# A change to a kernel

A Trainium2 kernel in raw Bass. Each change is traced through the code before it is run; then its result is given, and at the end why.

## The inputs

From the reference program:

~~~python
kernel_name = 'mk_metaformer_d2_conv_nhwc768_r4_f30307'
~~~

The reference program's inputs, by name, type and shape:

~~~text
x: float32 [4, 32, 32, 192]
L0_conv_qkv_w: float32 [576, 192]
L0_conv_qkv_b: float32 [576]
L0_conv_proj_w: float32 [192, 192]
L0_conv_proj_b: float32 [192]
L0_conv_rel_pos_h: float32 [63, 16]
L0_conv_rel_pos_w: float32 [63, 16]
L0_ffn_gate_w: float32 [8, 192]
L0_ffn_gate_bank: float32 [8, 192, 384]
L0_ffn_up_bank: float32 [8, 192, 384]
L0_ffn_down_bank: float32 [8, 384, 192]
L1_conv_qkv_w: float32 [576, 192]
L1_conv_qkv_b: float32 [576]
L1_conv_proj_w: float32 [192, 192]
L1_conv_proj_b: float32 [192]
L1_conv_rel_pos_h: float32 [63, 16]
L1_conv_rel_pos_w: float32 [63, 16]
L1_ffn_ln1_g: float32 [192]
L1_ffn_ln1_b: float32 [192]
L1_ffn_in_w: float32 [576, 192]
L1_ffn_in_b: float32 [576]
L1_ffn_out_w: float32 [192, 192]
L1_ffn_out_b: float32 [192]
L1_ffn_mlp_w1: float32 [192, 768]
L1_ffn_mlp_b1: float32 [768]
L1_ffn_mlp_w2: float32 [768, 192]
L1_ffn_mlp_b2: float32 [192]
L1_ffn_ln2_g: float32 [192]
L1_ffn_ln2_b: float32 [192]
L1_ffn_gate_w: float32 [4, 192]
L1_ffn_gate_b: float32 [4]
L1_ffn_exp_w1: float32 [4, 192, 768]
L1_ffn_exp_b1: float32 [4, 768]
L1_ffn_exp_w2: float32 [4, 768, 192]
L1_ffn_exp_b2: float32 [4, 192]
~~~

## The kernel

This version passes the check below. Parts that the changes do not touch are left out, as marked.

~~~python
from contextlib import ExitStack
import numpy as np
import concourse.bass as bass
from concourse import mybir
F32 = mybir.dt.float32
F16 = mybir.dt.float16
U32 = mybir.dt.uint32
ALU = mybir.AluOpType
ACT = mybir.ActivationFunctionType
AX = mybir.AxisListType
B, SIDE, C, NH, HD = 4, 32, 192, 12, 16
L = SIDE * SIDE
T = B * L
P = 128
TILES = T // P
CHUNK = 512
C0, C1 = P, C - P
GROUPS = 3
GH = NH // GROUPS
GW = GH * HD
KT = L // P
QSIDE = SIDE // 2
Q = QSIDE * QSIDE
PAIRS = B * NH // 2
RING = 3
HALF, HALVES = C // 2, 2 * B
R_REL = 0
R_QK = 64
R_MAX = 96
R_LOW = 97
R_END = R_LOW + HD
# ... lines 32 to 34 left out
class Pool:
# ... lines 36 to 39 left out
    def __exit__(self, *what):
        if what[0] is None:
# ... lines 42 to 63 left out
def layer_norm(nc, name, src, eps, stats, turned_to, ident, gain=None, shift=None, parts=None, inner=None, direct=False):
    with Pool(nc, name) as m:
# ... lines 66 to 74 left out
        with nc.Block() as block:
            @block.vector
            def _(dve):
# ... lines 78 to 95 left out
                if inner is not None:
# ... lines 97 to 109 left out
                if direct:
                    xa_hi, xa_lo, xb = parts
                    def low(n):
                        u, cols = n % 2, slice(n * CHUNK, (n + 1) * CHUNK)
# ... lines 114 to 138 left out
                if parts is not None:
# ... lines 140 to 150 left out
            def _(act):
                for turn in range(1 if inner is None else 2):
                    act.wait_ge(s_chain, MOMENTS * turn + VAR)
                    act.activation(std[:, :], var[:, :], ACT.Sqrt).then_inc(s_std, 1)
                if direct:
                    for n in range(TILES // 4):
                        act.wait_ge(s_turned, n + 3)
                        u, cols = n % 2, slice(n * CHUNK, (n + 1) * CHUNK)
# ... lines 159 to 161 left out
                with act.Fori(0, TILES // 8) as it:
                    for u in range(2):
                        act.wait_ge(s_turned, it * 2 + (u + 3))
                        cols = ts(it * 2 + u, CHUNK)
                        for k, (tile, n) in enumerate(((t0[u], C0), (t1[u], C1))):
                            scale = 1.0 if gain is None else gain[0:n, k:k + 1]
                            bias = 0.0 if shift is None else shift[0:n, k:k + 1]
                            act.activation(turned_to[k][0:n, cols], tile[0:n, :], ACT.Identity,
                                           bias=bias, scale=scale).then_inc(s_f32, 1)
                            if parts is not None:
# ... lines 172 to 174 left out
                        if parts is not None:
# ... lines 176 to 201 left out
def qkv(nc, name, parts, vt, w, scratch, spare=None):
    rel = "rel_h" in w
# ... lines 204 to 207 left out
    with Pool(nc, name) as m:
# ... lines 209 to 221 left out
        s_qk, s_qt, s_hi, s_lo, s_st = m.sem("qk"), m.sem("qt"), m.sem("hi"), m.sem("lo"), m.sem("st")
        s_v, s_vt = m.sem("v"), m.sem("vt")
        s_rel, s_rhi, s_rlo = m.sem("rel"), m.sem("rhi"), m.sem("rlo")
        s_byx = [m.sem(f"byx{k}") for k in range(2)]
        s_rst = [[m.sem(f"rst{k}{u}") for u in range(2)] for k in range(2)]
        if rel:
# ... lines 228 to 234 left out
        vt4 = vt[:, :].rearrange("p (a k f) -> p a k f", a=PAIRS, k=KT)
# ... lines 236 to 240 left out
        def at(c, g):
            return slice(g * T + c * CHUNK, g * T + (c + 1) * CHUNK)
        def store_rel(queue, g, k, b, half, part, bufs):
            rows = scratch["rel"][k, b * NH + g * GH:b * NH + (g + 1) * GH, half, part]
            queue.dma_start(rows.rearrange("h r n -> r h n"),
                            bufs[k][g % 2][C1 * half:C1 * (half + 1), b * L:(b + 1) * L]
                            ).then_inc(s_rst[k][g % 2], 16)
        with nc.Block() as block:
            @block.sync
            def _(sp):
                sp.dma_start(raw_a[:, 0:2 * C], w["wqk"][0:C0, :]).then_inc(s_w, 16)
                sp.dma_start(raw_a[:, 2 * C:W], w["wv"][0:C0, :]).then_inc(s_w, 16)
                for half in range(2):
                    rows = slice(C1 * half, C1 * (half + 1))
                    sp.dma_start(raw_b[rows, 0:2 * C], w["wqk"][C0:C, :]).then_inc(s_w, 16)
                    sp.dma_start(raw_b[rows, 2 * C:W], w["wv"][C0:C, :]).then_inc(s_w, 16)
                sp.dma_start(bqk[:, :], w["bqk"]).then_inc(s_b, 16)
                sp.dma_start(bv[:, :], w["bv"].broadcast_to([P, C])).then_inc(s_b, 16)
                if rel:
                    for k, key in enumerate(("rel_h", "rel_w")):
                        for h in range(GH):
                            sp.dma_start(raw[k][h * HD:(h + 1) * HD, :], w[key]).then_inc(s_tab, 16)
                    sp.dma_start(own[:, :], w["own"]).then_inc(s_tab, 16)
                for b in range(B):
                    for g in range(GROUPS):
                        sp.wait_ge(s_lo, (2 * b + 1) * GROUPS + g + 1)
                        row = (b * GROUPS + g) * GH
                        for s, at_row in ((0, 0), (1, GW)):
                            for part, buf in enumerate((high, low)):
                                sp.dma_start(scratch["qk"][s, row:row + GH, part, :, :],
                                             buf[at_row:at_row + GW, g * T + b * L:g * T + (b + 1) * L]
                                             ).then_inc(s_st, 16)
                if rel:
# ... lines 274 to 280 left out
                if rel:
# ... lines 282 to 285 left out
            def _(pool):
                pool.memset(bl[C1:P, :], 0.0).then_inc(s_zero, 1)
                pool.wait_ge(s_zero, 1)
                pool.memset(scale[0:GW, :], float(HD) ** -0.5).then_inc(s_init, 1)
                pool.memset(scale[GW:P, :], 1.0).then_inc(s_init, 1)
                pool.wait_ge(s_init, 2)
                if not rel:
# ... lines 293 to 302 left out
            def _(pe):
                pe.wait_ge(s_wl, 2)
                pe.wait_ge(s_zero, 1)
                def turned(c, g):
                    cols, wide, n = slice(c * CHUNK, (c + 1) * CHUNK), slice(g * P, (g + 1) * P), c * GROUPS + g
# ... lines 308 to 315 left out
                def values(t):
                    if t >= 4:
                        pe.wait_ge(s_vt, t - 3)
                    bank, tokens = vp[t % 4][:, 0:C], slice(t * P, (t + 1) * P)
# ... lines 320 to 329 left out
                if not rel:
# ... lines 331 to 336 left out
                for g in range(GROUPS):
                    top, rest = high[:, g * T:(g + 1) * T], low[:, g * T:(g + 1) * T]
                    for k in range(2):
                        if k:
                            for part in s_byx:
                                pe.wait_ge(part, (CHUNKS - 1) * GROUPS + g + 1)
                        for qq in range(8):
# ... lines 344 to 346 left out
                            for j in range(4):
                                r = 4 * qq + j
                                reach = slice((SIDE - 1 - r) * GH, (2 * SIDE - 1 - r) * GH)
# ... lines 350 to 361 left out
            def _(dve):
# ... lines 363 to 377 left out
                for c in range(CHUNKS):
                    for j in range(4):
                        t = 4 * c + j
                        dve.wait_ge(s_v, t + 1)
                        b, kt = t // KT, t % KT
                        dve.scalar_tensor_tensor(out=vt4[:, NH // 2 * b:NH // 2 * (b + 1), kt, :],
                                                 in0=vp[t % 4][:, 0:C].rearrange("p (g f) -> p g f", f=2 * HD),
                                                 scalar=1.0 / W_SCALE,
                                                 in1=bv[:, :].rearrange("p (g f) -> p g f", f=2 * HD),
# ... lines 387 to 392 left out
                    if rel and c:
                        turn_low(c - 1)
                    if rel and c == 0:
# ... lines 396 to 401 left out
                    if rel and c == 1:
# ... lines 403 to 406 left out
                if rel:
# ... lines 408 to 415 left out
            def _(act):
# ... lines 417 to 420 left out
                for c in range(CHUNKS):
# ... lines 422 to 430 left out
                    if rel and c == 0:
# ... lines 432 to 434 left out
                        act.activation(th[1][GW:P, :], tab[1][:, :], ACT.Identity).then_inc(s_wh, 1)
                if not rel:
                    return
                for g in range(GROUPS):
                    for k in range(2):
                        old_g, old_k = (g, 0) if k else (g - 1, 1)
                        if old_g >= 0:
                            act.wait_ge(s_rhi, old_g * 16 + 8 * old_k + 8)
                        if g == 2:
                            act.wait_ge(s_rst[k][0], 256)
                        for qq in range(8):
                            n = g * 16 + 8 * k + qq
                            act.wait_ge(s_rel, n + 1)
                            src, out, _ = rel_views(rp[qq % 4], rhi[k][g % 2], rhi[k][g % 2], k, qq)
                            act.activation(out, src, ACT.Identity).then_inc(s_rhi, 1)
                            if old_g >= 0:
                                store_rel(act, old_g, old_k, qq // 2, qq % 2, 0, rhi)
                act.wait_ge(s_rhi, GROUPS * 16)
                for qq in range(8):
                    store_rel(act, GROUPS - 1, 1, qq // 2, qq % 2, 0, rhi)
def row_of(q, r):
    return q.rearrange("p (b u s y x) -> p u y b s x", b=B, u=2, s=2, y=QSIDE)[:, r // QSIDE, r % QSIDE]
def column_of(q, r):
    return q.rearrange("p (n s x y) -> p s x n y", s=2, x=QSIDE, y=QSIDE)[:, r // QSIDE, r % QSIDE]
def row_bank(bank, k, j):
    if k == 0:
        return bank[:, :].rearrange("p (b s j x) -> p j b s x", b=B, s=2, j=4)[:, j]
    return bank[:, j * P:(j + 1) * P].rearrange("p (n y) -> p n y", y=QSIDE)
def rel_views(bank, part, high, k, qq):
    half, first = qq // 4, qq % 4 * 4
    if k == 0:
        src = bank[:, :].rearrange("p (b s m) -> p b s m", b=B, s=2)
        where = [t[:, :].rearrange("p (b u s m) -> p u b s m", b=B, u=2, s=2)[
            :, half, :, :, first * QSIDE:(first + 4) * QSIDE] for t in (part, high)]
    else:
        src = bank[:, :].rearrange("p (j n y) -> p n y j", j=4, y=QSIDE)
        where = [t[:, :].rearrange("p (n s y x) -> p s n y x", s=2, y=QSIDE, x=QSIDE)[
            :, half, :, :, first:first + 4] for t in (part, high)]
    return src, where[0], where[1]
def attention(nc, name, vt, rel, scratch, hot, ident16, by_pool, res, wo, bo, stats=None, room=None, spots=None, spare=None,
# ... lines 475 to 484 stand in the diff
        osb = [m.sb(f"o{u}", CHUNK) for u in range(RING)]
        pr = [[m.sb(f"p{h}{k}", L) for k in range(2)] for h in range(2)]
        mx = m.sb("mx", 2 * KT * 2)
        m32, m16 = m.sb("m32", 2 * KT), m.sb("m16", 2 * KT, F16)
        mrow = [m.sb(f"mrow{u}", P, F16, parts=2 * KT) for u in range(RING)]
        z, rz = m.sb("z", 64, parts=HALF), m.sb("rz", 64, parts=HALF)
        num, inv = ([spare[0:HALF, k * L:(k + 1) * L] for k in range(2)] if spare is not None else
                    [m.sb(f"t{k}", L, parts=HALF)[:, :] for k in range(2)])
        xh, xl = ctx or [m.sb(f"x{k}", HALVES * L, F16, parts=HALF)[:, :] for k in range(2)]
        pw = m.sb("pw", 2 * C, parts=HALF)
        pwh, pwl = (m.sb(n, 2 * C, F16, parts=HALF) for n in ("pwh", "pwl"))
        bias = m.sb("bias", C)
        s_rz = m.sem("rz")
        by_sync = {k: m.sem(f"{k}sync") for k in ("z", "rzst", "numinv")}
        past = by_pool["past"]
        by_pool["past"] += HALVES - 1
        s_mul, s_xh, s_x = m.sem("mul"), m.sem("xh"), m.sem("x")
        s_mul7, s_xh7, s_x7 = ([m.sem(f"{n}{c}") for c in range(2)] for n in ("mullast", "xhlast", "xlast"))
        s_pw, s_pwh, s_pwl, s_bias = m.sem("pw"), m.sem("pwh"), m.sem("pwl"), m.sem("bias")
        s_y, s_add, s_bn = m.sem("y"), m.sem("add"), m.sem("bn")
        heads = scratch["o"].rearrange("a (h c r) n -> (a h) c r n", h=2, c=2)
        zheads = scratch["rz"].rearrange("(h c) n -> h (c n)", c=2)
        sps = [m.ps(f"s{h}", L) for h in range(2)]
        mps = [m.ps(f"m{k}") for k in range(3)]
        ops = m.ps("o")
        s_ones = m.sem("ones")
        s_ld = [m.sem(f"ld{u}") for u in range(RING)]
        s_lm = [m.sem(f"lm{u}") for u in range(RING)]
        s_vs, s_mm, s_mx = m.sem("vs"), m.sem("maxprod"), m.sem("maxima")
        s_chain = m.sem("chain")
        s_m16, s_row, s_qm = m.sem("m16"), m.sem("maxrow"), m.sem("qamax")
# ... lines 516 to 539 stand in the diff
                to = qa[u][:, h * versions * L:(h + 1) * versions * L]
                for part, row in ((0, R_QK), (0, R_QK + HD), (1, R_LOW)):
                    src = scratch["qk"][0, head, part, :, :].rearrange("a r n -> (a r) n").unsqueeze(1)
                    sp.dma_start(to[row:row + HD, :].rearrange("p (v n) -> p v n", v=versions),
                                 src.broadcast_to([HD, versions, L])).then_inc(s_ld[u], 16)
                for k in range(2):
                    for half in range(2):
                        row = R_REL + 2 * QSIDE * k
                        src = scratch["rel"][k, head, half].rearrange("a p r n -> (a p r) n").unsqueeze(1)
                        dst = to[row:row + 2 * QSIDE, :].rearrange("p (u s n) -> p u s n", u=2, s=2)
                        dst = dst[:, half, :, :] if k == 0 else dst[:, :, half, :]
                        sp.dma_start(dst, src.broadcast_to([2 * QSIDE, 2, L])).then_inc(s_ld[u], 16)
        def load_maxima(sp, pair, u):
            for h in range(2):
                head = bass.ds(pair * 2 + h, 1)
                base = 64 * h
                sp.dma_start(km[u][base:base + HD, :],
                             scratch["qk"][1, head, 0, :, :].rearrange("a r n -> (a r) n")).then_inc(s_lm[u], 16)
                src = scratch["qk"][0, head, 0, :, :].rearrange("a r n -> (a r) n").unsqueeze(1)
                sp.dma_start(qm[u][base:base + HD, :].rearrange("p (v n) -> p v n", v=halves),
                             src.broadcast_to([HD, halves, L])).then_inc(s_lm[u], 16)
                if not rel:
                    continue
                src = scratch["rel"][0, head, :, 0].rearrange("a v r n -> (a r) v n")
                sp.dma_start(qm[u][base + HD:base + 2 * HD, :].rearrange("p (v n) -> p v n", v=halves),
                             src).then_inc(s_lm[u], 16)
                for half in range(2):
                    row = base + (2 + half) * HD
                    src = scratch["rel"][1, head, half, 0].rearrange("a r n -> (a r) n").unsqueeze(1)
                    sp.dma_start(qm[u][row:row + QSIDE, :].rearrange("p (v n) -> p v n", v=halves),
# ... lines 570 to 575 stand in the diff
                                 mrow[u][h * KT:(h + 1) * KT, :]).then_inc(s_at[v > 0], 16)
        EARLY = 22
        ROWS = 3
        items, PLAN = [(1, n) for n in range(EARLY, MAXES)] + [(2, n) for n in range(EARLY)], []
        for step in range(1, KT + 1):
            PLAN.append([[items.pop(0) for _ in range(2)] for _ in range(2)])
            if step == ROWS + 1:
                PLAN[-1][0].insert(0, (1, "row"))
        assert not items
        USES = [item for steps in PLAN for step in steps for item in step]
        START = [(0, n) for n in range(MAXES)] + [(1, 0), (1, 1), (0, "row")] + [(1, n) for n in range(2, EARLY)]
        def free(item, pair):
            if item[1] == "row":
                return s_qm, pair + (item[0] + 1)
            return s_mx, (pair + item[0]) * MAXES + (item[1] + 1)
        def use_bank(pe, pair, pos, item, u, skip=()):
            started = pair is None
            g = pos if started else len(START) + len(USES) * u + pos
            if item[1] == "row":
                banks = (pos,)
            else:
                banks = (pos, pos + 1) if item[1] % 2 == 0 else ()
            for before in (b - 3 for b in banks):
                if started:
                    if before >= 0:
                        pe.wait_ge(*free(START[before], 0))
                else:
                    while before >= 0 and USES[before][0] in skip:
                        before -= 3
                    pe.wait_ge(*free(USES[before], pair if before >= 0 else pair - 1))
            bank, q = mps[g % 3], 0 if started else pair
            v = (u + item[0]) % RING
            if item[1] == "row":
                pe.wait_ge(s_m16, q + (item[0] + 1))
                ins = pe.matmul(bank[0:2 * KT, 0:P], m16[:, :], ident16, start=True, stop=True)
                ins.then_inc(s_row, 1)
            else:
                n = item[1]
                h, qi, c = n % 2, n // 4, n // 2 % 2
                rows = slice(64 * h, 64 * h + RANK)
                q0 = (c if rel else 0) * L + qi * P
                ins = pe.matmul(bank[:, :], qm[v][rows, q0:q0 + P], km[v][rows, c * CHUNK:(c + 1) * CHUNK],
                                start=True, stop=True)
# ... lines 619 to 634 stand in the diff
            if kt == 0:
                pe.wait_ge(s_vs, pair * 2 + 2)
                pe.wait_ge(s_o, pair + 1)
            for h in range(2):
                for c in range(2):
                    row = 32 * (2 * h + c)
                    ins = pe.matmul(ops[row:row + 32, :], vs[u][:, (h * KT + kt) * 32:(h * KT + kt + 1) * 32],
                                    pr[h][kt % 2][:, c * CHUNK:(c + 1) * CHUNK], start=kt == 0, stop=kt == KT - 1)
            ins.then_inc(s_pv, 1)
        def pe_pair(pe, turn, pair, u, skip=()):
            pos = 0
            def maxima(steps):
                nonlocal pos
                for item in steps:
                    if item[0] not in skip:
                        if item == (2, 0):
                            pe.wait_ge(s_lm[(u + 2) % RING], (turn + (u + 2) // RING + 1) * (16 * MAX_LOADS) + CONST)
                        use_bank(pe, pair, pos, item, u, skip)
                    pos += 1
            for step in range(1, KT + 1):
                if step < KT:
                    for h in range(2):
                        score(pe, pair, u, h, step)
                elif 1 not in skip:
                    pe.wait_ge(s_ld[(u + 1) % RING], (turn + (u + 1) // RING + 1) * (16 * LOADS) + CONST)
                    for h in range(2):
                        score(pe, pair + 1, (u + 1) % RING, h, 0)
                maxima(PLAN[step - 1][0])
                weigh(pe, pair, u, step - 1)
                maxima(PLAN[step - 1][1])
        def bank_of(u, item):
            return mps[(len(START) + len(USES) * u + USES.index(item)) % 3]
        def dve_max(dve, pair, n, bank):
            dve.wait_ge(s_mm, pair * MAXES + (n + 1))
            dve.tensor_reduce(mx[:, n:n + 1], bank[:, :], AX.X, ALU.max).then_inc(s_mx, 1)
            if n < MAXES - 1:
                return
            dve.wait_ge(s_mx, pair * MAXES + MAXES)
            dve.tensor_reduce(m32[:, :].rearrange("p (h q) -> p h q", h=2),
                              mx[:, :].rearrange("p (q c h) -> p h q c", c=2, h=2),
# ... lines 675 to 677 left out
        def act_row(act, pair, u, bank):
            act.wait_ge(s_row, pair + 1)
            act.activation(mrow[u][:, :], bank[0:2 * KT, 0:P], ACT.Copy).then_inc(s_qm, 1)
        def dve_pair(dve, pair, u, skip=()):
            for item in USES:
                if item[0] not in skip and item[1] != "row":
                    dve_max(dve, pair + item[0], item[1], bank_of(u, item))
        def stage_values(pool, pair, u):
            src = vt[:, ts(pair, KT * 2 * HD)].rearrange("p (k f) -> p k f", k=KT)
            for h in range(2):
                dst = vs[u][:, h * KT * 32:(h + 1) * KT * 32].rearrange("p (k f) -> p k f", k=KT)
                pool.tensor_copy(dst[:, :, 0:HD], src[:, :, h * HD:(h + 1) * HD]).then_inc(s_vs, 1)
        def sums_of(i):
            return row_sums(scratch)[bass.ds(i * (4 * RING), 4 * RING), :].rearrange("r (q n) -> r q n", n=64)
        def load_sums(queue, i, s):
            queue.dma_start(z[:, :], sums_of(i)).then_inc(s["z"], 16)
            for c in range(2):
                queue.dma_start(num[:, c * CHUNK:(c + 1) * CHUNK], heads[bass.ds(i * (2 * RING), 2 * RING), c, 0:HD, :]
                                ).then_inc(s["numinv"], 16)
        def load_inverses(queue, i, done, s, stored):
            queue.wait_ge(s_rz, done)
            queue.dma_start(scratch["rz"][bass.ds(i * (4 * RING), 4 * RING), :].rearrange("r (q n) -> r q n", n=64),
                            rz[:, :]).then_inc(s["rzst"], 16)
            queue.wait_ge(s["rzst"], stored * 16)
            queue.dma_start(inv, zheads[bass.ds(i * (2 * RING), 2 * RING), :].unsqueeze(1).broadcast_to(
                [2 * RING, HD, L])).then_inc(s["numinv"], 16)
# ... lines 704 to 706 left out
        def project(pe):
            pe.wait_ge(s_pwl, 1)
            pe.wait_ge(s_e, PAIRS * 16)
            for i in range(TILES // 2):
                b = i // (KT // 2)
                if i % (KT // 2) == 0 and b < B - 1:
                    pe.wait_ge(s_x, 2 * b + 2)
                elif b == B - 1 and i % 2 == 0:
                    pe.wait_ge(s_x, HALVES - 1)
                    pe.wait_ge(s_x7[i % (KT // 2) // 2], 1)
                if i >= 4:
                    pe.wait_ge(s_add, i - 3)
                bank = yp[i % 4]
                for t in range(2 * i, 2 * i + 2):
                    out = bank[:, t % 2 * C:(t % 2 + 1) * C]
                    for j in range(2):
                        at = slice((2 * b + j) * L + t % KT * P, (2 * b + j) * L + (t % KT + 1) * P)
                        w = slice(j * C, (j + 1) * C)
                        pe.matmul(out, xh[:, at], pwh[:, w], start=j == 0, stop=False)
                        pe.matmul(out, xh[:, at], pwl[:, w], start=False, stop=False)
                        ins = pe.matmul(out, xl[:, at], pwh[:, w], start=False, stop=j == 1)
                ins.then_inc(s_y, 1)
        def add(dve, i):
            dve.wait_ge(s_y, i + 1)
            if i % 2 == 0:
                dve.wait_ge(s_bias, i // 2 + 1)
            cols = slice(2 * i * C, 2 * (i + 1) * C)
            dve.scalar_tensor_tensor(out=res[:, cols], in0=yp[i % 4][:, 0:2 * C], scalar=1.0 / W_SCALE,
                                     in1=res[:, cols], op0=ALU.mult, op1=ALU.add).then_inc(s_add, 1)
            if i:
                moments(dve, i - 1)
        def moments(dve, i):
            if stats is None:
                return
            dve.wait_ge(s_add, i + 1)
            for t in range(2 * i, 2 * i + 2):
                dve.bn_stats(stats[:, ts(t, 6)], res[:, ts(t, C)]).then_inc(s_bn, 1)
        def scale_last(engine, c):
            cols = slice(c * CHUNK, (c + 1) * CHUNK)
            engine.wait_ge(by_sync["numinv"], 48)
            engine.tensor_tensor(num[:, cols], num[:, cols], inv[:, cols], ALU.mult).then_inc(s_mul7[c], 1)
        def low_last(engine, c):
            cols, at = slice(c * CHUNK, (c + 1) * CHUNK), slice((HALVES - 1) * L + c * CHUNK,
                                                                (HALVES - 1) * L + (c + 1) * CHUNK)
            engine.wait_ge(s_xh7[c], 1)
            engine.tensor_tensor(xl[:, at], num[:, cols], xh[:, at], ALU.subtract).then_inc(s_x7[c], 1)
        yp = [sps[k // 2][:, k % 2 * CHUNK:(k % 2 + 1) * CHUNK] for k in range(4)]
        LAST = PAIRS // RING - 1
        LATE = [()] * (RING - 2) + [(2,), (1, 2)]
        with nc.Block() as block:
            @block.sync
            def _(sp):
# ... lines 759 to 764 stand in the diff
                        sp.dma_start(ka[u][R_REL:R_QK, h * L:(h + 1) * L], hot).then_inc(s_ld[u], 16)
                    load(sp, u, u)
                def refill(it, u, last):
                    place_rows(sp, it * RING + (u - 1), (u - 1) % RING)
                    if not last:
                        load_maxima(sp, it * RING + (u + 1), (u + 1) % RING)
                    sp.wait_ge(s_s, it * (16 * RING) + 16 * (u + 1 - RING))
                    load(sp, it * RING + u, u)
                first_maxima(0)
                first_load(0)
                first_maxima(1)
                place_rows(sp, 0, 0)
                first_load(1)
                first_maxima(2)
                first_load(2)
                load_maxima(sp, RING, 0)
                place_rows(sp, 1, 1)
                with sp.Fori(1, LAST) as it:
                    for u in range(RING):
                        refill(it, u, False)
                for u in range(RING):
                    refill(LAST, u, u == RING - 1)
                place_rows(sp, PAIRS - 1, RING - 1)
                sp.wait_ge(s_x, HALVES - 1)
                for u in range(RING):
                    sp.wait_ge(s_st[u], 16 * (PAIRS // RING + 1))
                load_sums(sp, HALVES - 1, by_sync)
                load_inverses(sp, HALVES - 1, HALVES, by_sync, 1)
            @block.gpsimd
            def _(pool):
                for u in range(RING):
                    stage_values(pool, u, u)
                pool.wait_ge(s_pw, 3 * 16)
                for n in range(TILES // 4):
                    tiles = res[:, 4 * n * C:4 * (n + 1) * C].rearrange("p (t f) -> p t f", t=4)
                    pool.tensor_tensor(tiles, tiles, bias[:, :].unsqueeze(1).broadcast_to([P, 4, C]),
                                       ALU.add).then_inc(s_bias, 1)
                with pool.Fori(1, PAIRS // RING) as it:
                    for u in range(RING):
                        pool.wait_ge(s_pv, it * (KT * RING) + KT * (u + 1 - RING))
                        stage_values(pool, it * RING + u, u)
                    for u in range(RING):
                        pool.wait_ge(s_st[u], it * 16 + 16)
                    load_sums(pool, it - 1, by_pool)
                    load_inverses(pool, it - 1, it, by_pool, it + past)
                    pool.wait_ge(by_pool["numinv"], it * 48 + past * 48)
                    pool.tensor_tensor(num, num, inv, ALU.mult).then_inc(s_mul, 1)
                    pool.wait_ge(s_mul, it)
                    pool.tensor_copy(xh[:, ts(it - 1, L)], num).then_inc(s_xh, 1)
                    pool.wait_ge(s_xh, it)
                    pool.tensor_tensor(xl[:, ts(it - 1, L)], num, xh[:, ts(it - 1, L)], ALU.subtract).then_inc(s_x, 1)
                    pool.wait_ge(s_x, it)
                scale_last(pool, 1)
                low_last(pool, 1)
            @block.tensor
            def _(pe):
                pe.wait_ge(s_ones, ONES)
                pe.wait_ge(s_lm[0], 16 * MAX_LOADS + CONST)
                for pos, item in enumerate(START):
                    if item == (1, 0):
                        pe.wait_ge(s_lm[1], 16 * MAX_LOADS + CONST)
                    use_bank(pe, None, pos, item, 0)
                pe.wait_ge(s_ld[0], 16 * LOADS + CONST)
                score(pe, 0, 0, 0, 0, first=True)
                score(pe, 0, 0, 1, 0, first=True)
                with pe.Fori(0, LAST) as it:
                    for u in range(RING):
                        pe_pair(pe, it, it * RING + u, u)
                for u in range(RING):
                    pe_pair(pe, LAST, LAST * RING + u, u, LATE[u])
                project(pe)
            @block.vector
            def _(dve):
                for u in range(RING):
                    ones = vs[u][:, :].rearrange("p (k f) -> p k f", f=32)
# ... lines 840 to 847 stand in the diff
                dve.wait_ge(s_pwh, 1)
                dve.scalar_tensor_tensor(out=pwl[:, :], in0=pw[:, :], scalar=W_SCALE, in1=pwh[:, :],
                                         op0=ALU.mult, op1=ALU.subtract).then_inc(s_pwl, 1)
                for pos, item in enumerate(START):
                    if item[1] != "row":
                        dve_max(dve, item[0], item[1], mps[pos % 3])
                for u in range(RING):
                    dve_pair(dve, u, u)
                with dve.Fori(1, LAST) as it:
                    for u in range(RING):
                        if u == 1:
                            invert(dve, by_pool, it + past)
                        dve_pair(dve, it * RING + u, u)
                for u in range(RING):
                    if u == 1:
                        invert(dve, by_pool, LAST + past)
                    dve_pair(dve, LAST * RING + u, u, LATE[u])
                for i in range(TILES // 2):
                    if i == 4:
                        invert(dve, by_sync, 1)
                    if i == 8:
                        scale_last(dve, 0)
                        low_last(dve, 0)
                    add(dve, i)
                moments(dve, TILES // 2 - 1)
                dve.wait_ge(s_add, TILES // 2)
            @block.scalar
            def _(act):
                def exp(pair, kt, h):
                    act.wait_ge(s_s, pair * 16 + (2 * kt + h + 1))
                    if kt >= 2:
                        act.wait_ge(s_pv, pair * KT + (kt - 1))
                    act.activation(pr[h][kt % 2][:, :], sps[h][:, :], ACT.Exp).then_inc(s_e, 1)
                def sums(turn, pair, u):
                    act.wait_ge(s_pv, pair * KT + KT)
                    act.wait_ge(s_st[u], (turn + 1) * 16)
                    act.activation(osb[u][:, :], ops[:, :], ACT.Copy).then_inc(s_o, 1)
                def store(pair, u):
                    act.wait_ge(s_o, pair + 2)
                    act.dma_start(scratch["o"][bass.ds(pair, 1)].rearrange("a p n -> (a p) n"),
                                  osb[u][:, :]).then_inc(s_st[u], 16)
                def act_pair(turn, pair, u, first=False, last=False):
                    for kt in range(KT):
                        for h in range(2):
                            exp(pair, kt, h)
                            if kt == ROWS + 1 and h == 0 and not last:
                                act_row(act, pair + 1, (u + 1) % RING, bank_of(u, (1, "row")))
# ... lines 895 to 903 left out
                act_row(act, 0, 0, mps[START.index((0, "row")) % 3])
# ... lines 905 to 917 left out
def row_sums(scratch):
    return scratch["o"].rearrange("a (s r) n -> (a s) r n", r=32)[:, HD, :]
E8 = 8
class Gates:
    def __init__(self, m, xt, w, experts, iota, bias=None, b2=None):
# ... lines 923 to 925 left out
        self.gb = m.sb("gb", experts) if bias is not None else None
        self.b2s = m.sb("b2", experts * C) if b2 is not None else None
        self.logits, self.value, self.comb, self.scaled = (
            m.sb(n, TILES * E8) for n in ("logits", "value", "comb", "scaled"))
        self.one = m.sb("one", TILES)
# ... lines 931 to 937 left out
        self.loads = 2 + (bias is not None) + (b2 is not None)
        self.count = (4 if bias is None else 2) + 10 + 5 + (3 if bias is None else 2) + 2
        self.count += 4 * experts if b2 is not None else 0
# ... lines 941 to 946 left out
    def load(self, act):
# ... lines 948 to 950 left out
        if self.bias is not None:
            act.dma_start(self.gb[:, :], self.bias.broadcast_to([P, self.experts])).then_inc(self.s_gw, 16)
        if self.b2 is not None:
# ... lines 954 to 973 left out
    def begin(self, dve, turned, s_free):
# ... lines 975 to 979 left out
        for i in range(2):
# ... lines 981 to 983 left out
            for t in range(4):
                to, psum = dst[:, t, :, 0:self.experts], src[:, t, :, 0:self.experts]
                if self.bias is None:
# ... lines 987 to 998 left out
    def steps(self, dve, chunk, res):
# ... lines 1000 to 1007 left out
        one = self.few[:, :]
# ... lines 1009 to 1011 left out
        key = value if self.bias is None else self.cube(self.key[:, :])
        def softmax():
            link(dve.tensor_copy(self.val[:, :], self.value[:, ts(chunk, 4 * E8)]))
            if self.bias is None:
# ... lines 1016 to 1038 left out
        def weights():
            link(dve.tensor_reduce(one, picked, AX.X, ALU.add))
            if self.bias is None:
# ... lines 1042 to 1046 left out
        def biases():
            for e in range(self.experts if self.b2 is not None else 0):
# ... lines 1049 to 1057 left out
def feed_forward(nc, name, parts, room, res, blocks, mt, w_up, w_down, ident, gate_bank=None, b_up=None, gate=None,
                 b_down=None, stats=None, final=None):
    gated = gate_bank is not None
# ... lines 1061 to 1069 left out
    with Pool(nc, name) as m:
# ... lines 1071 to 1078 left out
        bu = m.sb("bu", blocks * mt) if b_up is not None else None
        bd = m.sb("bd", C) if b_down is not None else None
# ... lines 1081 to 1090 left out
        n_b = (b_up is not None) + (b_down is not None)
# ... lines 1092 to 1099 left out
        def cut(blk):
            return slice(blk * bw, (blk + 1) * bw)
        with nc.Block() as block:
            @block.sync
            def _(sp):
                if b_up is not None:
                    sp.dma_start(bu[:, :], b_up).then_inc(s_b, 16)
                if b_down is not None:
# ... lines 1108 to 1119 left out
                if final is not None:
# ... lines 1121 to 1139 left out
            def _(pe):
                def rise(it, c, blk, first):
# ... lines 1142 to 1144 left out
                    for k in range(mt):
                        pe.wait_ge(s_h32 if gated else s_hh, unit(it, c, blk, k) + 1)
                        n = (c * blocks + blk) * mt + k
                        w = slice((blk * mt + k) * P, (blk * mt + k + 1) * P)
# ... lines 1149 to 1156 left out
                def fall(it, c, blk):
# ... lines 1158 to 1160 left out
                    for t in range(4):
                        for k in range(mt):
                            w = slice((blk * mt + k) * C, (blk * mt + k + 1) * C)
                            x = slice(k * CHUNK + t * P, k * CHUNK + (t + 1) * P)
# ... lines 1165 to 1169 left out
                def one_turn(it, first):
                    last = None if first else LAST_BLOCK
                    for c in range(per_turn):
                        for blk in range(blocks):
                            rise(it, c, blk, first)
                            if last is not None:
# ... lines 1176 to 1186 left out
            def _(act):
# ... lines 1188 to 1204 left out
                def one_turn(it, first):
                    last = None if first else LAST_UNIT
                    for c in range(per_turn):
                        for blk in range(blocks):
# ... lines 1209 to 1213 left out
                            for k in range(mt):
# ... lines 1215 to 1217 left out
                                if gated:
# ... lines 1219 to 1221 left out
                                    if last is not None:
# ... lines 1223 to 1244 left out
            def _(dve):
                def split_low(blk):
# ... lines 1247 to 1252 left out
                    cols = slice(blk * mt * C, (blk + 1) * mt * C)
                    dve.scalar_tensor_tensor(out=dl[:, cols], in0=raw_d[blk % 2][:, :], scalar=W_SCALE,
                                             in1=dh[:, cols], op0=ALU.mult, op1=ALU.subtract).then_inc(s_wl, 1)
                def low_part(it, c, blk, k):
# ... lines 1257 to 1260 left out
                    cols = slice(k * CHUNK, (k + 1) * CHUNK)
                    dve.tensor_tensor(hl[q % 2][:, cols], h32[:, i * CHUNK:(i + 1) * CHUNK], hh[q % 2][:, cols],
                                      ALU.subtract).then_inc(s_hl, 1)
                def collect(it, c, blk):
# ... lines 1265 to 1267 left out
                    for t in range(4):
# ... lines 1269 to 1271 left out
                        if gates is None:
# ... lines 1273 to 1280 left out
                def finish(chunk):
                    if final is not None:
                        cols = ts(chunk, 4 * C)
                        dve.tensor_tensor(res[:, cols], res[:, cols], final[0][:, cols], ALU.add).then_inc(s_fin, 1)
                    elif stats is not None:
# ... lines 1286 to 1288 left out
                def one_turn(it, first):
                    last, late = (None, None) if first else (LAST_BLOCK, LAST_UNIT)
                    for c in range(per_turn):
                        steps = gates.steps(dve, it * per_turn + c, res) if gates else []
                        for blk in range(blocks):
# ... lines 1294 to 1296 left out
                            for k in range(mt):
                                n = unit(it, c, blk, k)
                                i = q * mt + k
                                if gated:
# ... lines 1301 to 1306 left out
                                    if steps and blk < 2:
                                        steps.pop(0)()
                                    if late is not None:
# ... lines 1310 to 1313 left out
                            if last is not None:
                                collect(it, *last)
                            while steps and blk == (1 if gated else 0):
                                steps.pop(0)()
# ... lines 1318 to 1322 left out
                if bd is not None:
# ... lines 1324 to 1337 left out
def routed_experts(nc, name, res, rows, room, wide, stats, eps, ident, a, scratch, sent, experts, mt, w_gate, gate_bank,
# ... lines 1339 to 1349 left out
    xn, yd = scratch["xn"], scratch["yd"]
    with Pool(nc, name) as m:
# ... lines 1352 to 1366 left out
        one, low_one = m.sb("one", TILES), m.sb("lowone", TILES)
# ... lines 1368 to 1377 left out
        by_pick = rows[:, :].bitcast(F16)[:, 0:PAIR * SLOTS]
        at = PAIR * SLOTS
        hh = [half[0][:, at + u * mt * SPAN:at + (u + 1) * mt * SPAN] for u in range(2)]
        hl = [half[0][:, at + (2 + u) * mt * SPAN:at + (3 + u) * mt * SPAN] for u in range(2)]
        at = (PAIR * SLOTS + 1) // 2
        fetched = [room[1][:, at + u * 2 * C:at + (u + 1) * 2 * C] for u in range(AHEAD)]
        done = [rows[:, at + u * 2 * C:at + (u + 1) * 2 * C] for u in range(AHEAD)]
        at = PAIR * P
        rest = wide[:, :].bitcast(F16)
        xhi, xlo, xb = ([rest[:, at + (2 * k + u) * SPAN:at + (2 * k + u + 1) * SPAN] for u in range(2)] for k in range(3))
        at = (at + 6 * SPAN) // 2
# ... lines 1389 to 1393 left out
        turned, units, sums = banks[0:2], banks[2:6], banks[6:8]
# ... lines 1395 to 1408 left out
        def cut(blk):
            return slice(blk * bw, (blk + 1) * bw)
        def per_token(t):
            return t.unsqueeze(2).broadcast_to([P, TILES, experts])
        with nc.Block() as block:
            @block.sync
            def _(sp):
# ... lines 1416 to 1432 left out
                for n in range(T // CHUNK):
                    sp.wait_ge(s_norm, 4 * n + 4)
                    sp.dma_start(xn[n * CHUNK:(n + 1) * CHUNK, :].rearrange("(t p) f -> p t f", p=P),
                                 rows[:, n * 4 * C:(n + 1) * 4 * C].rearrange("p (t f) -> p t f", t=4)).then_inc(s_xn, 16)
# ... lines 1437 to 1447 left out
            def _(pool):
# ... lines 1449 to 1472 left out
                for n in range(T // CHUNK):
                    for k, tile in enumerate((rows, wide)):
# ... lines 1475 to 1480 left out
            def _(pe):
# ... lines 1482 to 1490 left out
                for n in range(T // CHUNK):
# ... lines 1492 to 1494 left out
                    for j in range(4):
                        t = 4 * n + j
                        pe.transpose(t0[n % 2][:, j * P:(j + 1) * P], rows[:, t * C:t * C + C0], ident)
                        ins = pe.transpose(t1[n % 2][0:C1, j * P:(j + 1) * P], rows[:, t * C + C0:(t + 1) * C], ident)
# ... lines 1499 to 1517 left out
                for k in range(PAIR):
                    one_lo, cols = lo_hot[:, k * P:(k + 1) * P], slice(k * SLOTS, (k + 1) * SLOTS)
                    pe.matmul(lists[:, 0:SLOTS], one_lo, by_place[:, cols], start=k == 0, stop=k == PAIR - 1)
                pe.wait_ge(s_picks, 1)
                for k in range(PAIR):
                    one_lo, cols = lo_hot[:, k * P:(k + 1) * P], slice(k * SLOTS, (k + 1) * SLOTS)
                    ins = pe.matmul(lists[:, P:P + SLOTS], one_lo, by_pick[:, cols], start=k == 0, stop=k == PAIR - 1)
                ins.then_inc(s_list, 1)
                def transposes(b):
# ... lines 1527 to 1530 left out
                    for j in range(2):
                        src, cols = fetched[b % AHEAD][:, j * C:(j + 1) * C], slice(j * P, (j + 1) * P)
# ... lines 1533 to 1551 left out
                def fall(b, e):
# ... lines 1553 to 1556 left out
                    for j in range(2):
                        for k in range(mt):
                            x = slice(k * SPAN + j * P, k * SPAN + (j + 1) * P)
# ... lines 1560 to 1578 left out
            def _(act):
# ... lines 1580 to 1589 left out
                for n in range(T // CHUNK):
                    act.wait_ge(s_turn, n + 1)
                    cols = slice(n * CHUNK, (n + 1) * CHUNK)
# ... lines 1593 to 1638 left out
            def _(dve):
# ... lines 1640 to 1655 left out
                for t in range(TILES):
                    dve.tensor_scalar(rows[:, t * C:(t + 1) * C], res[:, t * C:(t + 1) * C], mean[:, t:t + 1],
                                      rstd[:, t:t + 1], ALU.subtract, ALU.mult).then_inc(s_norm, 1)
                def split_low(blk):
# ... lines 1660 to 1666 left out
                    cols = slice(blk * mt * C, (blk + 1) * mt * C)
# ... lines 1668 to 1749 left out
                def low_part(n):
                    b, k = n // mt, n % mt
                    dve.wait_ge(s_hh, n + 1)
                    cols = slice(k * SPAN, (k + 1) * SPAN)
# ... lines 1754 to 1769 left out
                for n in range(T // CHUNK):
                    dve.wait_ge(s_back[n], 128)
                    for k, tile in enumerate((rows, wide)):
                        if k:
                            dve.wait_ge(s_add, 8 * n + 4)
                        for t in range(4 * n, 4 * n + 4):
                            cols = slice(t * C, (t + 1) * C)
# ... lines 1777 to 1783 left out
def turn(nc, name, src, parts, ident):
    xa_hi, xa_lo, xb = parts
    with Pool(nc, name) as m:
# ... lines 1787 to 1789 left out
        with nc.Block() as block:
# ... lines 1791 to 1801 left out
            def _(act):
                for n in range(TILES // 4):
                    act.wait_ge(s_t, n + 1)
                    cols = slice(n * CHUNK, (n + 1) * CHUNK)
# ... lines 1806 to 1808 left out
            def _(dve):
                for n in range(TILES // 4):
                    cols = slice(n * CHUNK, (n + 1) * CHUNK)
# ... lines 1812 to 1815 left out
def build(nc, a, out, stop=99):
    with ExitStack() as ctx:
# ... lines 1818 to 1824 left out
        iota, cols = sb("iota", 8), sb("cols", 8)
        stats = sb("stats", TILES * 6)
        scratch = {
            "qk": nc.dram_tensor("qk_parts", [2, B * NH, 2, HD, L], F16, kind="Internal").ap(),
            "rel": nc.dram_tensor("rel_parts", [2, B * NH, 2, 2, QSIDE, L], F16, kind="Internal").ap(),
            "o": nc.dram_tensor("o_sums", [B * NH // 2, P, CHUNK], F32, kind="Internal").ap(),
            "xn": nc.dram_tensor("normed_rows", [T, C], F32, kind="Internal").ap(),
            "yd": nc.dram_tensor("expert_rows", [(2 * T // SPAN + 7) * SPAN, C], F32, kind="Internal").ap(),
            "rz": nc.dram_tensor("rz_rows", [2 * B * NH, CHUNK], F32, kind="Internal").ap(),
# ... lines 1834 to 1867 left out
        def conv(l):
# ... lines 1869 to 1871 left out
            stages.append(lambda: qkv(nc, l + "qkv", thirds(y), vt, w, scratch, hidden))
            stages.append(lambda: attention(nc, l + "att", vt, True, scratch, a["hot"], ident16[:, :], by_pool, x, a[f"{l}_wo"],
                                            a[f"{l}_bo"], stats, room, a["spots"], spare=y[:, T:T + 2 * L]))
        conv("c0")
        stages.append(lambda: routed_experts(nc, "f0", x, y, xt, vt, stats, 1e-5, idn, a, scratch, sent, 8, 3,
# ... lines 1877 to 1879 left out
        def hidden_qkv():
            with nc.sbuf_tensor("f1_parts", [P, TILES * C], F32) as wide:
                layer_norm(nc, "h", y, 1e-5, stats, xt, idn, gain=cols[:, 0:2], shift=cols[:, 2:4],
                           parts=thirds(wide), inner=x)
                qkv(nc, "f1qkv", thirds(wide), vt, w1, scratch)
        stages.append(hidden_qkv)
        stages.append(lambda: attention(nc, "f1att", vt, False, scratch, None, ident16[:, :], by_pool, y, a["f1_wo"], a["f1_bo"],
# ... lines 1887 to 1896 left out
def _attn(inputs, l, qkv_w, qkv_b, proj_w, proj_b):
# ... lines 1898 to 1900 left out
    groups = [slice(GW * g, GW * (g + 1)) for g in range(GROUPS)]
# ... lines 1902 to 1909 left out
def host_arrays(inputs):
# ... lines 1911 to 1940 left out
    a["own"] = (np.arange(GW)[:, None] // HD == np.arange(GH)[None]).astype(np.float32) * np.float32(HD ** 0.5)
    token = np.arange(L)
    row, column = (np.equal.outer(np.arange(QSIDE), t) for t in (token % Q // QSIDE, token % QSIDE))
    a["hot"] = np.concatenate([row, row, column, column]).astype(np.float16)
    wide = np.equal.outer(np.arange(SIDE), token % Q % QSIDE + token // Q % 2 * QSIDE)
    a["spots"] = np.concatenate([row, wide]).astype(np.float16)
# ... lines 1947 to 1959 left out
~~~

## The check

Each version is built for the chip and then run in the instruction-level simulator with its race detector on. The run must end, and the outputs must be finite and agree with the reference within bounds. A version can fail by a data race, a semaphore race, a deadlock, NaN or inf, wrong values, a read of memory that it has not written, or a refusal by the build. The simulator fills memory that was never written with NaN and refuses most reads of bytes that still belong to an earlier tile. The race detector takes semaphore waits and drains, with what follows from them, as order. Queue order serves between TensorE's matmuls and transposes, except in the row-tile case below; on another engine it does not order a compute instruction's write after an earlier compute instruction's read, whatever the distance. It also counts as data races, when nothing orders them, two engines on one PSUM bank and 32-partition quadrant, reads included; two matmuls from different row tiles of one tiling mode into one bank and quadrant; and two Pool instructions in which different Q7 cores both read or both write the same 16 partitions, the cores being counted from each operand's start partition. A wait on an engine's compute instruction covers its earlier compute instructions. Most reads of SBUF or PSUM bytes last written under another tensor's name are refused, padding included.

## Change 1, to the kernel above

~~~diff
--- before.py
+++ after.py
@@ -475,10 +475,12 @@
               ctx=None):
     with Pool(nc, name) as m:
         versions = QUARTERS if rel else 1
+        LOW = P // 2
+        CHUNK_ROWS = ((0, 0), (1, LOW))
         qa = room or [m.sb(f"qa{u}", 2 * L, F16) for u in range(RING)]
         ka = [m.sb(f"ka{u}", 2 * L, F16) for u in range(RING)]
         halves = 2 if rel else 1
-        RANK = 64 if rel else HD
+        RANK = 64 if rel else 3 * HD
         qm = [m.sb(f"qm{u}", halves * L, F16) for u in range(RING)]
         km = [m.sb(f"km{u}", L, F16) for u in range(RING)]
         vs = [m.sb(f"vs{u}", 2 * KT * 32) for u in range(RING)]
@@ -516,24 +518,27 @@
         s_s, s_e, s_pv = m.sem("scores"), m.sem("exp"), m.sem("pv")
         s_o, s_at = m.sem("out"), [m.sem(f"maxplaced{k}") for k in range(2)]
         s_st = [m.sem(f"st{u}") for u in range(RING)]
-        LOADS = 3 + (2 * 7 if rel else 3)
+        LOADS = 3 + 2 * 7 if rel else 12
         CONST = 2 * 16 if rel else 0
         MAX_LOADS = 2 * (5 if rel else 2)
         MAXES = 2 * 2 * KT
-        ONES = 2 * RING + (0 if rel else 2 * RING)
+        ONES = 2 * RING if rel else 5 * RING
         def queries(h, version, first, count):
             at = (h * versions + version) * L + first
             return slice(at, at + count)
         def load(sp, pair, u):
             heads = bass.ds(pair * 2, 2)
-            for part, row in ((0, R_QK), (1, R_QK + HD), (0, R_LOW)):
-                sp.dma_start(ka[u][row:row + HD, :].rearrange("p (h n) -> p h n", h=2),
-                             scratch["qk"][1, heads, part, :, :].rearrange("h r n -> r h n")).then_inc(s_ld[u], 16)
+            for base in (R_QK,) if rel else (0, LOW):
+                for part, row in ((0, base), (1, base + HD), (0, base + R_LOW - R_QK)):
+                    sp.dma_start(ka[u][row:row + HD, :].rearrange("p (h n) -> p h n", h=2),
+                                 scratch["qk"][1, heads, part, :, :].rearrange("h r n -> r h n")).then_inc(s_ld[u], 16)
             if not rel:
-                for part, row in ((0, R_QK), (0, R_QK + HD), (1, R_LOW)):
-                    sp.dma_start(qa[u][row:row + HD, :].rearrange("p (h n) -> p h n", h=2),
-                                 scratch["qk"][0, heads, part, :, :].rearrange("h r n -> r h n")
-                                 ).then_inc(s_ld[u], 16)
+                for c, base in CHUNK_ROWS:
+                    cols = slice(c * CHUNK, (c + 1) * CHUNK)
+                    for part, row in ((0, base), (0, base + HD), (1, base + R_LOW - R_QK)):
+                        sp.dma_start(qa[u][row:row + HD, :].rearrange("p (h n) -> p h n", h=2)[:, :, cols],
+                                     scratch["qk"][0, heads, part, :, cols].rearrange("h r n -> r h n")
+                                     ).then_inc(s_ld[u], 16)
                 return
             for h in range(2):
                 head = bass.ds(pair * 2 + h, 1)
@@ -570,6 +575,14 @@
                                  src.broadcast_to([QSIDE, halves, L])).then_inc(s_lm[u], 16)
         def place_rows(sp, pair, u):
             sp.wait_ge(s_qm, pair + 1)
+            if not rel:
+                for c, base in CHUNK_ROWS:
+                    row = base + R_MAX - R_QK
+                    for h in range(2):
+                        tiles = slice(h * KT + c * KT // 2, h * KT + (c + 1) * KT // 2)
+                        sp.dma_start(qa[u][row:row + 1, queries(h, 0, c * CHUNK, CHUNK)],
+                                     mrow[u][tiles, :]).then_inc(s_at[0], 16)
+                return
             for v in range(versions):
                 for h in range(2):
                     sp.dma_start(qa[u][R_MAX:R_MAX + 1, queries(h, v, 0, L)],
@@ -619,16 +632,22 @@
                 ins.then_inc(s_mm, 1)
         def score(pe, pair, u, h, kt, first=False):
             if kt == 0:
-                pe.wait_ge(s_at[0], (pair + 1) * 32)
+                pe.wait_ge(s_at[0], (pair + 1) * (32 if rel else 64))
             if not first:
                 pe.wait_ge(s_e, pair * 16 + (2 * kt + h - 1))
             version = kt * P // Q if rel else 0
             if rel and kt == Q // P:
                 pe.wait_ge(s_at[1], (pair + 1) * (32 * (versions - 1)))
             kcol = slice(h * L + kt * P, h * L + (kt + 1) * P)
-            for c in range(2):
-                ins = pe.matmul(sps[h][:, c * CHUNK:(c + 1) * CHUNK], ka[u][0:R_END, kcol],
-                                qa[u][0:R_END, queries(h, version, c * CHUNK, CHUNK)], start=True, stop=True)
+            if rel:
+                steps = ((slice(0, R_QK), 0, True), (slice(R_QK, R_END), 1, True),
+                         (slice(R_QK, R_END), 0, False), (slice(0, R_QK), 1, False))
+            else:
+                steps = [(slice(base, base + R_END - R_QK), c, None) for c, base in CHUNK_ROWS]
+            for rows, c, opens in steps:
+                ins = pe.matmul(sps[h][:, c * CHUNK:(c + 1) * CHUNK], ka[u][rows, kcol],
+                                qa[u][rows, queries(h, version, c * CHUNK, CHUNK)],
+                                start=opens is not False, stop=opens is not True)
             ins.then_inc(s_s, 1)
         def weigh(pe, pair, u, kt):
             pe.wait_ge(s_e, pair * 16 + (2 * kt + 2))
@@ -759,6 +778,8 @@
                 def first_maxima(u):
                     for h in range(2 if rel else 0):
                         sp.dma_start(km[u][64 * h + HD:64 * h + 64, :], spots).then_inc(s_lm[u], 16)
+                    if not rel:
+                        sp.wait_ge(s_ones, ONES)
                     load_maxima(sp, u, u)
                 def first_load(u):
                     for h in range(2 if rel else 0):
@@ -840,8 +861,9 @@
                     dve.memset(ones[:, :, HD:32], 1.0).then_inc(s_ones, 1)
                     dve.memset(ka[u][R_MAX:R_MAX + 1, :], 1.0).then_inc(s_ones, 1)
                     if not rel:
-                        for buf in (qa, ka):
-                            dve.memset(buf[u][R_REL:R_QK, :], 0.0).then_inc(s_ones, 1)
+                        dve.memset(ka[u][R_MAX - R_QK:R_MAX - R_QK + 1, :], 1.0).then_inc(s_ones, 1)
+                        for t in (qm, km):
+                            dve.memset(t[u][:, :], 0.0).then_inc(s_ones, 1)
                 for u in range(RING):
                     dve.sem_inc(s_st[u], 16)
                 dve.sem_inc(s_o, 1)
~~~

### Trace

1. The hunks, in order.
- Hunk 1: adds `LOW = 64` and `CHUNK_ROWS = ((0, 0), (1, 64))`; non-rel `RANK` goes from 16 to 48 (rows of `qm`, `km`).
- Hunk 2: non-rel `LOADS` becomes 12 and `ONES` becomes 15; non-rel `load` writes `ka`, `qa` at bases 0 and 64 (`s_ld`).
- Hunk 3: non-rel `place_rows` issues four DMAs from `mrow` into `qa` rows 32 and 96 (`s_at[0]`).
- Hunk 4: `score` waits for 64 a pair on `s_at[0]` when non-rel; the rel matmuls are split into rows 0:64 and 64:113 into `sps[h]`; the non-rel ones use rows 0:49 and 64:113.
- Hunk 5: non-rel `first_maxima` waits on `s_ones`.
- Hunk 6: non-rel memsets: `ka` row 32 to 1.0, `qm` and `km` to 0.0; the zeroing of rows 0:64 of `qa`, `ka` goes.

2. Counts. `3 + 2 * 7 if rel else 12` parses as 17 for rel, as before. Non-rel `load` issues 2 × 3 DMAs for `ka` and 2 × 3 for `qa`, which is 12. Per `u`, the non-rel DVE increments `s_ones` for `ones`, `ka` row 96, `ka` row 32, `qm` and `km`: 5 × 3 = 15 = `ONES`. Rel keeps 2 × 3 = 6. Non-rel `place_rows` adds 4 × 16 = 64 to `s_at[0]`, and `score` waits 64 for pair 0 and 24 × 64 = 1536 for pair 23. All four totals agree with their waits.

3. The order of stages. `conv("c0")` appends `attention(..., True, ...)` before `f1att` with `False`, so the rel form of `score` is met first.

4. The rel `score`, by hand. `sps[h]` is `m.ps(f"s{h}", L)`, 1024 columns. `CHUNK = 512` fp32 columns is 2 KiB, one bank, so `c` selects a bank: call them bank A (`c = 0`) and bank B (`c = 1`). The stationary operand `ka[u][rows, kcol]` has 128 columns, so every matmul writes all 128 partitions, all four quadrants. For pair 0, h 0, kt 0:
- M1: rows 0:64, bank A, start True, stop False.
- M2: rows 64:113, bank B, start True, stop False.
- M3: rows 64:113, bank A, start False, stop True.
- M4: rows 0:64, bank B, start False, stop True, `.then_inc(s_s, 1)`.

5. Are the sums right? Bank A gets rows 0:64 (M1) plus 64:113 (M3), bank B gets 64:113 (M2) plus 0:64 (M4). Each is the old contraction over `0:R_END`. M2's start clears the written bits of its own bank only, so M1's partial sum in bank A survives. The arithmetic is that of the old version.

6. Do M1 and M3 come from different row tiles? The Trainium skill, "TensorE: Matmul & The Clock Gate", states that the row tile position follows the partition at which the operands start in SBUF. M1 starts at partition 0 with 64 rows; M3 starts at partition 64 with 49 rows. Both fit half the array, so they are row tiles (0) and (64) of the same 64-row tiling. The old single matmul covered 113 rows from partition 0 and had one tile only.

7. What orders M3 after M1 in bank A? The loop `for rows, c, opens in steps:` holds only `pe.matmul`. There is no `wait_ge` and no drain between the four, and only M4 increments anything. All waits of `score` (`s_at[0]`, `s_e`, `s_at[1]`) stand above the loop. Only queue order is left, and the check accepts queue order between TensorE instructions except across row tiles of one tiling mode in one bank and quadrant. M2 in between changes nothing: it is itself tile (64), joined to M1 by queue order across row tiles, so it carries no order from M1 to M3. The Trainium skill, "PSUM — Partial Sum Buffer", states that two TensorE writes from different row tiles of one tiling mode into one bank and quadrant collide and that software must synchronise them. M1 and M3 write bank A, columns 0:512, quadrants 0 to 3, unordered. M2 and M4 do the same in bank B. This is a data race in the call `score(pe, 0, 0, 0, 0, first=True)`, and it recurs in every rel `score` up to pair 23, kt 7.

8. Can anything fail before that call? `place_rows`, `load` and the DVE memsets are unchanged for rel, and rel `RANK` stays 64. Operands `ka[u][64:113]` and `qa[u][64:113]` start at 64, a permitted tile position, and both start at the same partition. The rows read are those the old matmul read, written by the same loads under the same names. For the build, the new non-rel operands start at 0 and 64, the memset at partition 32 is one row like the one at 96, and no tile grows. The printed lines give no ground for a refusal.

9. The non-rel `score`. With `opens` None, start and stop are both True. Rows 0:49 write bank A and rows 64:113 write bank B, so each bank of `sps[h]` sees one tile only. The next write of that bank waits on `s_e` at `pair * 16 + (2 * kt + h - 1)`, the exp that read it. No shared bank arises here.

10. Who writes the non-rel rows? Base 0 in `ka`: 0:16, 16:32 and 33:49 by `load`, row 32 by the new memset. Base 64: 64:80, 80:96, 97:113 by `load`, row 96 by the old memset. In `qa`, base 0 gets columns 0:512 of each head and base 64 gets 512:1024, exactly what `queries(h, 0, c * CHUNK, CHUNK)` reads. Rows 32 and 96 come from `mrow` tiles 0:4 and 4:8 for h 0, 8:12 and 12:16 for h 1: 4 × 128 = 512 elements each. The removed zeroing took four increments' worth per two buffers out of `ONES`, which step 2 accounts for, and rows 49:64 are no longer read.

11. The non-rel maxima. Rows 0:48 and 64:112 of `qm`, `km` are read; `load_maxima` writes 0:16 and 64:80, and the rest is the memset zero, adding nothing. The DMA after the memset is ordered by `sp.wait_ge(s_ones, ONES)`, and TensorE by `pe.wait_ge(s_ones, ONES)`. These matmuls change row tile with `h` over the three `mps` banks; bank reuse goes through the `free(...)` waits in `use_bank`, which the diff leaves alone. Any fault here would come stages after step 7.

12. Weighing. Counts, coverage and sums close in steps 2, 5, 10 and 11. The fault of step 7 is structural and present on every schedule: two row tiles accumulate into one bank and quadrant with no wait between them, at the first score of the first attention. The version is expected to fail there as a data race, before any value is compared.

Verdict before the run: it fails with a data race (chance of passing: 6 in 100).

### Result

The version failed with a data race.

~~~text
PsumBankConflict: PSUM bank conflict (core 0): PE WRITE(c0att_s0) and the earlier PE WRITE(c0att_s0) both use PSUM bank 0, partitions 0-31, and nothing orders them: the earlier instruction is PE instruction #880 and engine PE is only synchronized with PE instructions through #876. PSUM collision: two Tensor Engine matmuls from different row tiles (stationary operands at SBUF partitions 0 and 64, tiling mode 64x128) write the same PSUM bank quadrant (partitions 0-127 and 0-127) without ordering. The PE array runs different row tiles of one tiling mode concurrently; on trn2 this is NRT error 1004 (PSUM_COLLISION) at 4 or more fp32 columns per matmul and silently wrong sums at 1-2 columns.
Prior Instruction I-2901 :  PE Matmult wait:S[c0att_maxplaced0]>=32 out=[dt.float32@c0att_s0_set:[[1024, 128], [1, 512]]] in=[dt.float16@xt0_set:[[8192, 64], [1, 512]], dt.float16@c0att_ka0_set:[[2048, 64], [1, 128]]] start_tensor_calc=True stop_tensor_calc=False tile_size=(64, 128) tile_position=(0, 0) 
Current Instruction I-2903 :  PE Matmult out=[dt.float32@c0att_s0_set:[[1024, 128], [1, 512]]] in=[dt.float16@xt0_set+524288:[[8192, 49], [1, 512]], dt.float16@c0att_ka0_set+131072:[[2048, 49], [1, 128]]] start_tensor_calc=False stop_tensor_calc=True tile_size=(64, 128) tile_position=(64, 0) 
~~~

## Trying a fix

Step 7 found this fault: I-2901 is its M1 (row tile 0, bank A) and I-2903 its M3 (row tile 64, same bank), PE synchronized only through #876 while M1 is #880. A repair needs one completion wait between the opening pair M1, M2 and the closing pair, which serves both banks.

~~~diff
--- before.py
+++ after.py
@@ -517,4 +517,5 @@
         s_m16, s_row, s_qm = m.sem("m16"), m.sem("maxrow"), m.sem("qamax")
         s_s, s_e, s_pv = m.sem("scores"), m.sem("exp"), m.sem("pv")
+        s_open = m.sem("opened")
         s_o, s_at = m.sem("out"), [m.sem(f"maxplaced{k}") for k in range(2)]
         s_st = [m.sem(f"st{u}") for u in range(RING)]
@@ -646,7 +647,11 @@
                 steps = [(slice(base, base + R_END - R_QK), c, None) for c, base in CHUNK_ROWS]
             for rows, c, opens in steps:
+                if opens is False and c == 0:
+                    pe.wait_ge(s_open, pair * 16 + (2 * kt + h + 1))
                 ins = pe.matmul(sps[h][:, c * CHUNK:(c + 1) * CHUNK], ka[u][rows, kcol],
                                 qa[u][rows, queries(h, version, c * CHUNK, CHUNK)],
                                 start=opens is not False, stop=opens is not True)
+                if opens is True and c == 1:
+                    ins.then_inc(s_open, 1)
             ins.then_inc(s_s, 1)
         def weigh(pe, pair, u, kt):
~~~

M2 increments s_open and its completion covers M1, so M3 and M4 follow both openings. Scores run in the order of pair, kt, h, so score n waits for exactly n + 1 increments, 384 at the last. M4 still signals s_s, and reuse of sps[h] still waits on s_e. The risks are one more semaphore, and a hidden fault in the non-rel stage. Chance of passing: 82 in 100.

The patched version passed the check.

The pass confirms that the wait on `s_open` orders the closing pair after the opening pair in both banks, and that the non-rel stage, the forecast's stated risk, meets the check. The patch cures the fault and keeps the split: M1 and M2 stay unordered, as do M3 and M4. The single wait also holds M3 until M2 has completed, although M3's bank needs M1 alone and queue order within row tile 64 already puts M3 after M2. A simulator pass settles nothing about the chip.

## Why change 1 failed

The deciding rule is in the message and in the Trainium skill, "PSUM — Partial Sum Buffer": different row tiles of one tiling mode may not write one bank and quadrant unsynchronised. Before the change, one matmul over `0:R_END` wrote each bank, so no second tile did.

A chip may be harmed: at 512 columns per matmul, above the threshold of 4, overlapping writes raise error 1004 (not run on a chip).

The trace in hindsight. The trace's forecast was right, and steps 6 and 7 decided it. The message confirms the 64-row tiling that step 6 inferred from the row counts.

Step 10 is false in "four increments' worth per two buffers": the removed loop gave 2 increments per `u`, 6 in all; `ONES` went from 12 to 15.

Step 8's finding of no ground for a build refusal holds: the kernel built. The M2/M4 conflict in the second bank was not reached in the failing run; in the patched version the same wait orders that pair too. The patched version's pass bears out the conclusions of steps 9 to 11, that phrase of step 10 apart, for the simulator only. Step 4 took the dtype of `m.ps` from left-out lines; the message shows float32.

To carry over. When a change splits a matmul's contraction into partition ranges with different start partitions, list the PSUM bank each piece writes, and check that two row tiles of one tiling mode never share a bank and quadrant without a semaphore wait or drain between them.
